# A change to a kernel

A Trainium2 kernel in raw Bass. Each change is traced through the code before it is run; then its result is given, and at the end why.

## The inputs

From the reference program:

~~~python
kernel_name = 'mk_metaformer_d1_conv_nhwc128_321da1'
~~~

The reference program's inputs, by name, type and shape:

~~~text
x: float32 [16, 128, 128, 128]
L0_conv_wq: float32 [128, 128]
L0_conv_bq: float32 [128]
L0_conv_wk: float32 [128, 128]
L0_conv_bk: float32 [128]
L0_conv_wv: float32 [128, 128]
L0_conv_bv: float32 [128]
L0_conv_wo: float32 [128, 128]
L0_conv_bo: float32 [128]
L0_conv_gamma: float32 [128]
L0_conv_beta: float32 [128]
L0_ffn_gate_w: float32 [64, 128]
L0_ffn_gate_b: float32 [64]
L0_ffn_weight1: float32 [64, 129, 512]
L0_ffn_weight2: float32 [64, 513, 128]
~~~

## The kernel

This version passes the check below. Parts that the changes do not touch are left out, as marked.

~~~python
from contextlib import ExitStack
import concourse.bass as bass
from concourse import mybir
F32 = mybir.dt.float32
U32 = mybir.dt.uint32
ALU = mybir.AluOpType
ACT = mybir.ActivationFunctionType
AX = mybir.AxisListType.X
P = 128
W = 128
TI = 4
NI = P // TI
IC = 4
NK = NI // IC
TC = TI * IC
CW = TC * W
IW = TI * W
XR = 4
NO = 3
HEADS = 8
E = 64
K = 8
EPS_C, EPS_O, EPS_T = 1e-6, 1e-5, 1e-5
SI = 8
NS = NI // SI
# ... lines 26 to 44 stand in the diff
    out_v = out.rearrange("b c h w -> c b (h w)")
    rows_v = out.rearrange("b c h w -> (b c h) w")
    with ExitStack() as ctx:
        def sb(name, shape, dt=F32):
            return ctx.enter_context(nc.sbuf_tensor(name, shape, dt))
        def bank(name):
            return ctx.enter_context(nc.psum_tensor(name, [P, 512], F32))
        def sem(name):
            return ctx.enter_context(nc.semaphore(name))
# ... lines 54 to 91 stand in the diff
        pos = sb("pos", [P, 2 * NS * K])
        hot = sb("hot", [P, K, 2 * NS * K])
        tok8 = sb("tok8", [P, K]); e8 = sb("e8", [P, K]); eL = sb("eL", [P, 2, NS])
        sm = sb("sm", [P, 2 + 2 * NS])
        top8 = sb("top8", [P, K])
        TV = sb("TV", [P, NB * 4])
        TK = sb("TK", [P, NB * 4])
# ... lines 99 to 114 left out
        EQ = place(0, NB, 4, P)
        D = place(0, 2, 4, P)
        first = place(0, 2, 4, P)
        before = place(0, P)
        fold = place(0, E)
        FW = place(0, 2, 4, E)
# ... lines 121 to 131 left out
        V = place(1, 2, 4, W)
        CS = 4
        C = place(1, CS, 4, W)
        WR = 8
        wring = place(1, WR, 2 * HID)
# ... lines 137 to 153 stand in the diff
        s_rows = [sem(f"s_rows{i}") for i in range(4)]; s_sc = [sem(f"s_sc{i}") for i in range(CS)]
        s_w = [sem(f"s_w{i}") for i in range(WR)]
        tnames = ("rowf idx diag row eq fst nf idxs rbn rvar rln rr wv cen fw pmm p_done "
                  "bt btc h hb ht o ot xt v cmm c").split()
        R_ = {n: sem("r_" + n) for n in tnames}
        def val(b):
            c, it = b
            return c if it is None else it * 2 + c
        def cnt(b, per, extra):
            c, it = b
            base = c * per + extra
            return base if it is None else it * (2 * per) + base
        def item(b, t, lag, per=1):
            c, it = b
            off, i = divmod(t - lag, NI)
# ... lines 169 to 174 stand in the diff
            return n if it is None and rest == 0 and 0 <= n < NB else None
        def wait(eng, s, value):
            if not (isinstance(value, int) and value <= 0):
                eng.wait_ge(s, value)
        def dma_uses(b, extra=0):
            c, it = b
# ... lines 181 to 192 stand in the diff
        def utile(b, i, j):
            o = (i % IC) * IW + j * W
            return U[:, b[0] % 2, i // IC, o:o + W]
        def pair(ap, n):
            return ap[:, 2 * n * W:(2 * n + 2) * W].rearrange("p (h w) -> p w h", h=2)
        NCONST = 16 * 11
# ... lines 199 to 206 stand in the diff
            sp.dma_start(bet[:, :], beta.rearrange("(a n) -> a n", a=1).to_broadcast([P, W])).then_inc(s_const, 16)
            sp.dma_start(gwn[:, 0, :], gate_w).then_inc(s_const, 16)
            for g in range(2):
                sp.dma_start(gb2[g * E:(g + 1) * E, :], gate_b.rearrange("(e a) -> e a", a=1)).then_inc(s_const, 16)
            def body(b):
# ... lines 212 to 218 stand in the diff
                    if r := item(b, t, L_STORE, IC):
                        a, k = r
                        n = a[0] % 2 * NK + k
                        wait(sp, s_acc[n], dma_uses(a))
                        bv = val(a)
# ... lines 224 to 230 stand in the diff
            sp.dma_start(b1s, w1[:, W, :]).then_inc(s_bias, 16)
            sp.dma_start(b2s, w2[:, HID, :]).then_inc(s_bias, 16)
            def weights(e, n, s, first):
                if not first:
# ... lines 235 to 243 left out
            for q in range(CS):
                sp.wait_ge(s_sc[q], 64 * (NB // CS))
        @block.gpsimd
        def _(pool):
            gp = nc.gpsimd
# ... lines 249 to 254 stand in the diff
            hd = P // HEADS
            mv = mask[:, :].rearrange("p (h d) -> p h d", d=hd)
            gp.affine_select(out=mv, in_=mv, compare_op=ALU.is_ge, fill=-1e30, base=0,
                             pattern=[[-hd, HEADS], [0, hd]], channel_multiplier=1).then_inc(s_iota, 1)
            for g in range(2):
                pv = pick[:, g, :].rearrange("p (r e) -> p r e", r=2)
                gp.affine_select(out=pv, in_=pv, compare_op=ALU.not_equal, fill=1.0, base=-g * E,
                                 pattern=[[0, 2], [-1, E]], channel_multiplier=1).then_inc(s_iota, 1)
            pool.wait_ge(s_iota, 7)
            gp.affine_select(out=mv, in_=mv, compare_op=ALU.is_ge, fill=-1e30, base=hd - 1,
                             pattern=[[hd, HEADS], [0, hd]], channel_multiplier=-1).then_inc(s_iota, 1)
# ... lines 266 to 279 stand in the diff
                    gp.memset(before, 1.0).then_inc(s_prep, 1)
                    gp.memset(allone, 1.0).then_inc(s_prep, 1)
                    gp.iota(boff, pattern=[[HW, NB]], base=0, channel_multiplier=0,
                            allow_small_or_imprecise_dtypes=True).then_inc(s_prep, 1)
                    pool.wait_ge(s_prep, 3)
                    gp.affine_select(out=before, in_=before, compare_op=ALU.is_gt, fill=0.0,
                                     base=0, pattern=[[-1, P]], channel_multiplier=1).then_inc(s_prep, 1)
                pool.wait_ge(R_["idx"], n + 1)
                wait(pool, R_["rbn"], n - 3)
                for j in range(4):
                    gp.indirect_dma_start(out=R[:, n, j, :], out_offset=None, in_=rows_v,
                                          in_offset=bass.IndirectOffsetOnAxis(ap=idx[:, n, j:j + 1], axis=0),
# ... lines 292 to 323 stand in the diff
            for g in range(0, NB, CS):
                for j in range(4):
                    for n in range(g, g + CS):
                        q = n % CS
# ... lines 328 to 331 left out
                        gp.indirect_dma_start(out=rows_v,
                                              out_offset=bass.IndirectOffsetOnAxis(ap=idxs[:, n, j:j + 1], axis=0),
                                              in_=C[:, q, j, :], in_offset=None,
                                              bounds_check=NB * P * P - 1, oob_is_err=False,
                                              compute_op=ALU.add).then_inc(s_sc[q], 16)
        @block.scalar
# ... lines 338 to 343 stand in the diff
                        a, i = r
                        act.wait_ge(S["tru"], cnt(a, NI, i + 1))
                        wait(act, S["gram"], cnt(a, NI, i - 1))
                        sc.activation(UT[:, i % 2, :], T0[:, :], ACT.Copy).then_inc(S["ut_ready"], 1)
# ... lines 348 to 388 stand in the diff
                        act.wait_ge(S["seg_nm"], cnt(a, NS, s + 1))
                        sc.activation(LTS[:, s % 2, :], LTS[:, s % 2, :], ACT.Exp, bias=NM[:, a[0] % 2, s:s + 1],
                                      accum_out=CD[:, a[0] % 2, 2 * NS * K + s:2 * NS * K + s + 1]).then_inc(S["seg_exp"], 1)
                    if (r := item(b, t, S_ATT, NI)):
                        a, _ = r
# ... lines 394 to 396 left out
                    if (r := item(b, t, S_TEXP, NI)):
                        a, _ = r
# ... lines 399 to 415 left out
            for n in range(NB):
                act.wait_ge(R_["cmm"], n + 1)
                wait(act, s_sc[n % CS], n // CS * 64)
                sc.activation(C[:, n % CS, :, :].rearrange("p j w -> p (j w)"), O[n % 2][:, :], ACT.Copy).then_inc(R_["c"], 1)
        @block.tensor
        def _(pe):
# ... lines 422 to 443 stand in the diff
                        pe.wait_ge(S["ut_ready"], cnt(a, NI, i + 1))
                        if i == 0:
# ... lines 446 to 459 stand in the diff
                        pe.wait_ge(S["seg_exp"], cnt(a, NS, NS))
                        c, it = a
                        pe.wait_ge(S["mt_ready"], cnt(a, 1, 2 if it is not None else min(2, NB - c)))
                        n = 2 * NS * K + NS
# ... lines 464 to 478 stand in the diff
                        pe.wait_ge(S["a1s"], cnt(a, 1, 1))
                        te.matmul(MB[:, 0:P], wT[:, 0, :], A1s[:, :], start=True, stop=False)
                        te.matmul(MB[:, 0:P], bqk[:, 0, :], hbk[:, :], start=False, stop=True).then_inc(S["att"], 1)
                    if (r := item(b, t, S_WP, NI)):
                        a, _ = r
                        pe.wait_ge(S["p_ready"], cnt(a, 1, 1))
                        te.matmul(MB[:, 0:P], At[:, :], wT[:, 2, :], start=True, stop=True).then_inc(S["wp"], 1)
# ... lines 486 to 529 stand in the diff
                        te.matmul((G, O[2])[n % 2][:, :], allone, D[:, n % 2, :, :].rearrange("p j w -> p (j w)"),
                                  start=True, stop=True).then_inc(R_["row"], 1)
                    if (n := late(b, t, S_POOL + 1)) is not None:
                        pe.wait_ge(R_["fw"], n + 1)
                        wait(pe, R_["p_done"], n - 1)
                        for j in range(4):
                            last = te.matmul(O[n % 2][:, 0:E], R[:, n, j, :], FW[:, n % 2, j, :], start=(j == 0), stop=(j == 3))
# ... lines 537 to 545 left out
            def hidden(n, s, uses):
                pe.wait_ge(s_w[s], uses)
                for c in range(HC):
                    last = te.matmul((G, O[2])[s % 2][:, c * NB:(c + 1) * NB], wring[:, s, c * P:(c + 1) * P],
                                     PT[:, bass.ds(n, 1), :], start=True, stop=True)
                last.then_inc(R_["h"], 1)
            def output(n, s):
                pe.wait_ge(R_["ht"], n + 1)
                wait(pe, R_["ot"], n - 1)
                for c in range(HC):
                    last = te.matmul((T0, T1)[s % 2][:, 0:NB], wring[:, s, HID + c * P:HID + (c + 1) * P],
# ... lines 557 to 571 left out
            for n in range(NB):
# ... lines 573 to 577 left out
                for j in range(4):
                    last = te.matmul(O[n % 2][:, j * P:(j + 1) * P], EQ[:, n, j, :], V[:, n % 2, j, :], start=True, stop=True)
                last.then_inc(R_["cmm"], 1)
        @block.vector
        def _(dve):
# ... lines 583 to 589 left out
            link(ve.tensor_scalar(hbk[:, :], bqk[:, 1, :], float(HW), None, ALU.mult))
            link(ve.tensor_reduce(gws[:, 0:1], gwn[:, 0, :], AX, ALU.add))
            link(ve.tensor_scalar(gws[:, 1:2], gws[:, 0:1], 1.0 / W, None, ALU.mult))
            ve.tensor_scalar(gwn[:, 1, :], gwn[:, 0, :], gws[:, 1:2], None, ALU.subtract).then_inc(s_setup, 1)
# ... lines 594 to 623 stand in the diff
                        n = 2 * NS * K + NS
                        mv = MB[:, 0:2 * n].rearrange("p (g n) -> p g n", g=2)
                        ve.tensor_copy(XV[:, :, :], mv[:, :, 0:NS * K])
                        ve.tensor_copy(XT[:, :, :], mv[:, :, NS * K:2 * NS * K])
                        ve.tensor_copy(XS[:, :, :], mv[:, :, 2 * NS * K:n]).then_inc(S["crossed"], 1)
# ... lines 629 to 636 left out
                        dve.wait_ge(S["t1"], cnt(a, 4, 2))
                        ve.tensor_copy(tpf[:, :], tp[:, :]).then_inc(S["t1"], 1)
                        dve.wait_ge(S["t1"], cnt(a, 4, 3))
# ... lines 640 to 650 stand in the diff
                        ve.tensor_copy(A1s[:, :], MB[:, 0:P]).then_inc(S["a1s"], 1)
                    if (r := item(b, t, S_ATT, NI)):
                        a, _ = r
                        dve.wait_ge(S["att"], cnt(a, 1, 1))
                        ve.scalar_tensor_tensor(At[:, :], MB[:, 0:P], SCALE, mask[:, :], ALU.mult, ALU.add).then_inc(S["att_s"], 1)
                        dve.wait_ge(S["att_s"], cnt(a, 1, 1))
                        ve.tensor_reduce(mx[:, 0:1], At[:, :], AX, ALU.max, negate=True).then_inc(S["nmx"], 1)
                    if (r := item(b, t, S_ATT + 1, NI)):
                        a, _ = r
# ... lines 660 to 662 left out
                        ve.tensor_scalar(At[:, :], At[:, :], mx[:, 2:3], None, ALU.mult).then_inc(S["p_ready"], 1)
                    if (r := item(b, t, S_WP, NI)):
                        a, _ = r
                        dve.wait_ge(S["wp"], cnt(a, 1, 1))
                        ve.tensor_copy(WPs[:, :], MB[:, 0:P]).then_inc(S["wps"], 1)
                    if (r := item(b, t, S_MT, NI)):
# ... lines 669 to 681 stand in the diff
                        if i % IC == 0:
# ... lines 683 to 719 stand in the diff
                        ve.max(CD[:, q, s * K:(s + 1) * K], LTS[:, s % 2, :]).then_inc(S["seg_v"], 1)
                    if (r := item(b, t, L_MAXI, SI)):
                        a, s = r
# ... lines 723 to 725 left out
                        ve.max_index(CI[:, q, s * K:(s + 1) * K], CD[:, q, s * K:(s + 1) * K], LTS[:, s % 2, :]).then_inc(S["seg_i"], 1)
                        ve.tensor_scalar(NM[:, q, s:s + 1], CD[:, q, s * K:s * K + 1], -1.0, None, ALU.mult).then_inc(S["seg_nm"], 1)
                    if (r := item(b, t, S_CAND, NI)):
                        a, _ = r
# ... lines 730 to 740 stand in the diff
                        M = 2 * NS * K
                        dve.wait_ge(S["t1"], cnt(a, 4, 4))
                        xt = XT[:, :, :].rearrange("p g n -> p (g n)").unsqueeze(1).to_broadcast([P, K, M])
                        ve.tensor_tensor(hot[:, :, :], hot[:, :, :], xt, ALU.mult).then_inc(S["t2"], 1)
                        dve.wait_ge(S["t2"], cnt(a, 5, 1))
                        ve.tensor_reduce(tok8[:, :], hot[:, :, :], AX, ALU.add).then_inc(S["t2"], 1)
                    if (r := item(b, t, S_FIN, NI)):
                        a, _ = r
# ... lines 749 to 756 left out
                        bv = val(a)
                        for g in range(2):
                            h = slice(g * E, (g + 1) * E)
                            ve.tensor_scalar(TV[h, bass.ds(bv * 4, 4)], e8[h, g * 4:g * 4 + 4], sm[h, 1:2], None, ALU.mult)
                            last = ve.tensor_copy(TK[h, bass.ds(bv * 4, 4)], tok8[h, g * 4:g * 4 + 4])
# ... lines 762 to 770 left out
                    if (n := late(b, t, S_POOL)) is not None:
# ... lines 772 to 775 left out
                        for m in range(2):
                            last = ve.bn_stats(stR[:, q, 2 * m:2 * m + 2, :].rearrange("p n s -> p (n s)"),
# ... lines 778 to 784 left out
                        ve.tensor_tensor(wvb[:, q, :], TV[:, n * 4:n * 4 + 4], rR[:, q, :], ALU.mult).then_inc(R_["wv"], 1)
# ... lines 786 to 848 left out
~~~

## The check

Each version is built for the chip and then run in the instruction-level simulator with its race detector on. The run must end, and the outputs must be finite and agree with the reference within bounds. A version can fail by a data race, a semaphore race, a deadlock, NaN or inf, wrong values, a read of memory that it has not written, or a refusal by the build. The simulator fills memory that was never written with NaN and refuses most reads of bytes that still belong to an earlier tile.

## Change 1, to the kernel above

~~~diff
--- before.py
+++ after.py
@@ -26,19 +26,18 @@
 SW = SI * TI // 2 * P
 HID = 512
 HC = HID // P
-L_LOAD, L_BNA, L_STA, L_U, L_TRU, L_UT, L_GRAM = 0, 6, 10, 11, 17, 18, 19
-S_MUT, S_G, S_A1, S_ATT, S_WP, S_MT = 49, 51, 52, 53, 55, 56
-L_MY, L_BNO, L_N, L_GB = 57, 58, 59, 60
-L_BNZ, L_STZ, L_STORE = 67, 71, 66
-L_TRZ, L_ZT, L_LOG, L_SC, L_TR2, L_LTE = 70, 71, 72, 73, 73, 74
-L_MAX, L_MAXI, L_EXP = 82, 86, 87
-S_CAND, S_CROSS, S_TOP, S_TEXP, S_FIN = 111, 112, 112, 114, 115
-S_GATH, S_POOL, STEP = 70, 72, 1
+L_LOAD, L_BNA, L_RA, L_NMU, L_U, L_TRU, L_UT, L_GRAM = 0, 6, 10, 11, 12, 14, 15, 16
+S_G, S_A1, S_ATT, S_WP, S_MT = 48, 50, 51, 53, 54
+L_MY, L_BNO, L_RO, L_Y, L_BETA, L_ACC = 55, 56, 57, 59, 60, 64
+L_BNZ, L_STORE, L_RZ, L_ZN = 67, 67, 71, 72
+L_TRZ, L_ZT, L_LOG, L_LTE = 73, 74, 75, 76
+L_MAX, L_MAXI, L_EXP = 85, 87, 88
+S_CAND, S_CROSS, S_TOP, S_TEXP, S_FIN = 112, 113, 114, 115, 116
+S_GATH, S_POOL, STEP = 71, 73, 1
 def program(nc, x, wq, bq, wk, bk, wv, wo, gamma, beta, gate_w, gate_b, w1, w2, out):
     NB = x.shape[0]
     HW = x.shape[2] * x.shape[3]
     SCALE = float(HW) ** -0.5
-    LOOP0, LOOPS = 4, (NB - 4) // 2
     LAST = NB + 3
     assert LAST * NI > S_FIN + (NB - 1) * NI and LAST * NI > NB * NI + S_POOL + STEP * (NB - 1)
     x_v = x.rearrange("b c h w -> c b (h w)")
@@ -54,38 +53,38 @@
         U = sb("U", [P, 2, NK, CW])
         xa = sb("xa", [P, XR, CW])
         UT = sb("UT", [P, 2, IW])
-        zT = sb("zT", [P, 2, IW])
-        Ls = sb("Ls", [P, 2, TI * E])
+        zT = sb("zT", [P, 3, IW])
+        zn = sb("zn", [P, 2, IW])
         LTS = sb("LTS", [P, 2, SW])
         ident = sb("ident", [P, P])
         pick = sb("pick", [P, 2, P])
         gam = sb("gam", [P, W])
         bet = sb("bet", [P, W])
         mask = sb("mask", [P, P])
-        nat = sb("nat", [P, 4, P])
+        wvn = sb("wvn", [P, P])
         wT = sb("wT", [P, 3, P])
         bqk = sb("bqk", [1, 2, P])
         hbk = sb("hbk", [1, P])
         gwn = LTS[0:E, 0, 0:2 * W].rearrange("p (n w) -> p n w", n=2)
+        nat = LTS[:, 1, 0:3 * P].rearrange("p (n f) -> p n f", n=3)
         gws = sb("gws", [E, 2])
         gwT = sb("gwT", [P, E])
         gb2 = sb("gb2", [P, 1])
         stA = sb("stA", [P, 2, TC, 3])
-        vA = sb("vA", [P, TC]); sA = sb("sA", [P, TC]); rA = sb("rA", [P, 2, TC])
-        MU = sb("MU", [P, 2, P])
-        MUT = sb("MUT", [P, 2, P])
-        Gs = sb("Gs", [P, P]); A1s = sb("A1s", [P, P]); At = sb("At", [P, P])
-        WPs = sb("WPs", [P, P])
+        sA = sb("sA", [P, TC]); rA = sb("rA", [P, 2, TC]); nA = sb("nA", [P, 2, TC])
+        eps = sb("eps", [P, 3])
+        Gs = sb("Gs", [P, P]); A1s = sb("A1s", [P, P])
+        At, WPs = Gs, A1s
         mx = sb("mx", [P, 3])
         MT = sb("MT", [P, 2, P])
-        stO = sb("stO", [P, 2, TI, 3])
-        vO = sb("vO", [P, 2, TI]); sO = sb("sO", [P, 2, TI]); rO = sb("rO", [P, 2, TI]); mO = sb("mO", [P, 2, TI])
+        stO = sb("stO", [P, 2, 2 * TI, 3])
+        sO = sb("sO", [P, 2 * TI]); rO = sb("rO", [P, 2, 2 * TI])
         stZ = sb("stZ", [P, 2, TC, 3])
-        vZ = sb("vZ", [P, TC]); sZ = sb("sZ", [P, TC]); rZ = sb("rZ", [P, 2, TC])
+        sZ = sb("sZ", [P, TC]); rZ = sb("rZ", [P, 2, TC])
         CD = sb("CD", [P, 2, 2 * NS * K + NS])
         CI = sb("CI", [P, 2, NS * K], U32)
         NM = sb("NM", [P, 2, NS])
-        ci = sb("ci", [P, 2, NS * K], U32)
+        ci = sb("ci", [P, 3, NS * K], U32)
         soff = sb("soff", [P, NS * K])
         XV = sb("XV", [P, 2, NS * K]); XT = sb("XT", [P, 2, NS * K]); XS = sb("XS", [P, 2, NS])
         tv = sb("tv", [P, K]); tp = sb("tp", [P, K], U32); tpf = sb("tpf", [P, K]); ng = sb("ng", [P, 1])
@@ -137,17 +136,16 @@
         R = xa[:, :, :].rearrange("p a (b j w) -> p (a b) j w", j=4, w=W)
         w1v = w1.rearrange("e d h -> d e h")
         w2v = w2[:, 0:HID, :].rearrange("e (c p) o -> p e c o", p=P)
-        T0, T1, G, LM, LT = (bank(n) for n in ("T0", "T1", "G", "LM", "LT"))
+        T0, T1, G, MB, LT = (bank(n) for n in ("T0", "T1", "G", "MB", "LT"))
         O = [bank(f"O{i}") for i in range(NO)]
-        L, MB = LM[:, 0:TI * E], LM[:, TI * E:512]
-        s_const = sem("s_const"); s_iota = sem("s_iota"); s_setup = sem("s_setup"); s_wtp = sem("s_wtp"); s_wtc = sem("s_wtc")
+        s_const = sem("s_const"); s_iota = sem("s_iota"); s_eps = sem("s_eps"); s_setup = sem("s_setup"); s_wtp = sem("s_wtp"); s_wtc = sem("s_wtc")
         s_x = [sem(f"s_x{i}") for i in range(XR)]
         s_acc = [sem(f"s_acc{i}") for i in range(2 * NK)]
         s_store = [sem(f"s_store{i}") for i in range(2 * NK)]
         s_setup_dve = sem("s_setup_dve")
-        names = ("a_bn a_var a_ln a_rstd a_mu u_ready tru ut_ready gram mut muts g g_copied a1 a1s att att_s "
-                 "nmx pexp prs p_ready wp wps mt mt_ready my o_bn o_var o_ln o_r o_rs n_done pool_g gb "
-                 "z_bn z_var z_ln z_r trz zt_ready lg l_scaled tr2 lt_done seg_v seg_i seg_nm seg_exp "
+        names = ("a_bn a_ln a_rstd a_nmu u_ready tru ut_ready gram g_copied a1 a1s att att_s "
+                 "nmx pexp prs p_ready wp wps mt mt_ready my o_bn o_ln o_r scaled y gb "
+                 "z_bn z_ln z_r zn trz zt_ready lg lt_done seg_v seg_i seg_nm seg_exp "
                  "tick c1 cand cross crossed t1 t2 texp fin").split()
         S = {n: sem("s_" + n) for n in names}
         s_tail = sem("s_tail"); s_prep = sem("s_prep"); s_bias = sem("s_bias")
@@ -169,6 +167,9 @@
             if it is None and not 0 <= c + off < NB:
                 return None
             return ((c + off, it), i // per) if i % per == 0 else None
+        def pair_of(b, t, lag):
+            r = item(b, t, lag)
+            return (r[0], r[1] // 2) if r and r[1] % 2 == 1 else None
         def late(b, t, start):
             c, it = b
             n, rest = divmod((c - NB) * NI + t - start, STEP)
@@ -181,12 +182,7 @@
             base = 16 * (c // 2 + 1 + extra)
             return base if it is None else it * 16 + base
         def bodies(eng, body):
-            for c in range(LOOP0):
-                body((c, None))
-            with eng.Fori(0, LOOPS) as it:
-                body((LOOP0, it))
-                body((LOOP0 + 1, it))
-            for c in range(NB, LAST):
+            for c in range(LAST):
                 body((c, None))
         def chunk(b, k):
             return U[:, b[0] % 2, k, :]
@@ -199,8 +195,9 @@
         block = ctx.enter_context(nc.Block())
         @block.sync
         def _(sp):
-            for i, w in enumerate((wq, wk, wv, wo)):
+            for i, w in enumerate((wq, wk, wo)):
                 sp.dma_start(nat[:, i, :], w).then_inc(s_const, 16)
+            sp.dma_start(wvn[:, :], wv).then_inc(s_const, 16)
             sp.dma_start(bqk[:, 0, :], bq.rearrange("(a n) -> a n", a=1)).then_inc(s_const, 16)
             sp.dma_start(bqk[:, 1, :], bk.rearrange("(a n) -> a n", a=1)).then_inc(s_const, 16)
             sp.dma_start(gam[:, :], gamma.rearrange("(a n) -> a n", a=1).to_broadcast([P, W])).then_inc(s_const, 16)
@@ -212,7 +209,7 @@
                 for t in range(NI):
                     if r := item(b, t, L_LOAD, IC):
                         a, k = r
-                        wait(sp, S["u_ready"], cnt(a, NK, k - XR + 1))
+                        wait(sp, S["u_ready"], cnt(a, NI, IC * (k - XR + 1)))
                         bv = val(a)
                         sp.dma_start(xa[:, k % XR:k % XR + 1, :],
                                      x_v[:, bass.ds(bv, 1), k * CW:(k + 1) * CW]).then_inc(s_x[k % XR], 16)
@@ -224,7 +221,7 @@
                         sp.dma_start(out_v[:, bass.ds(bv, 1), k * CW:(k + 1) * CW],
                                      U[:, a[0] % 2, k:k + 1, :]).then_inc(s_store[n], 16)
             bodies(sp, body)
-            sp.wait_ge(S["trz"], NB * NI)
+            sp.wait_ge(S["zn"], NB * NI)
             for n in range(2 * NK):
                 sp.wait_ge(s_store[n], 16 * (NB // 2))
             sp.sem_inc(s_tail, 1)
@@ -249,6 +246,8 @@
             gp.memset(ident[:, :], 0.0).then_inc(s_iota, 1)
             gp.memset(mask[:, :], 0.0).then_inc(s_iota, 1)
             gp.memset(pick[:, :, :], 0.0).then_inc(s_iota, 1)
+            for n, e in enumerate((EPS_C, EPS_O, EPS_T)):
+                gp.memset(eps[:, n:n + 1], e).then_inc(s_eps, 1)
             pool.wait_ge(s_iota, 3)
             gp.affine_select(out=ident[:, :], in_=ident[:, :], compare_op=ALU.not_equal, fill=1.0, base=0,
                              pattern=[[-1, P]], channel_multiplier=1).then_inc(s_iota, 1)
@@ -266,14 +265,16 @@
             for g in range(2):
                 pool.wait_ge(s_iota, 8 + g)
                 gp.iota(soff[g * E:(g + 1) * E, :].rearrange("p (s k) -> p s k", k=K),
-                        pattern=[[2 * SI * TI // 2, NS], [0, K]], base=g, channel_multiplier=0,
+                        pattern=[[SI * TI, NS], [0, K]], base=g * TI, channel_multiplier=0,
                         allow_small_or_imprecise_dtypes=True).then_inc(s_iota, 1)
             pool.wait_ge(s_iota, 10)
             gp.iota(pos[:, :], pattern=[[1, 2 * NS * K]], base=0, channel_multiplier=0,
                     allow_small_or_imprecise_dtypes=True).then_inc(s_iota, 1)
             pool.wait_ge(s_const, NCONST)
-            gam_b = gam[:, :].unsqueeze(1).to_broadcast([P, 2 * TI, W])
-            bet_b = bet[:, :].unsqueeze(1).to_broadcast([P, 2 * TI, W])
+            bet_b = bet[:, :].unsqueeze(1).to_broadcast([P, TI, W])
+            def rows(a, i):
+                o = i % IC * IW
+                return chunk(a, i // IC)[:, o:o + IW].rearrange("p (h w) -> p h w", w=W)
             def gather(n):
                 if n == 0:
                     pool.wait_ge(s_tail, 1)
@@ -292,32 +293,39 @@
                                           ).then_inc(s_rows[n % 4], 16)
             def body(b):
                 for t in range(NI):
-                    if r := item(b, t, L_U, IC):
+                    if r := item(b, t, L_NMU, IC):
                         a, k = r
                         pool.wait_ge(S["a_rstd"], cnt(a, NK, k + 1))
-                        wait(pool, S["trz"], cnt(a, NI, IC * k + IC - 2 * NI))
-                        wait(pool, s_store[a[0] % 2 * NK + k], dma_uses(a, -1))
-                        gp.tensor_tensor(chunk(a, k).rearrange("p (h w) -> p h w", w=W),
-                                         xa[:, k % XR, :].rearrange("p (h w) -> p h w", w=W),
-                                         rA[:, k % 2, :].unsqueeze(2).to_broadcast([P, TC, W]),
-                                         ALU.mult).then_inc(S["u_ready"], 1)
-                    if r := item(b, t, L_GB):
-                        a, i = r
-                        if i % 2 == 1:
-                            p = i // 2
-                            pool.wait_ge(S["n_done"], cnt(a, NI, i + 1))
-                            o = p % 2 * 2 * IW
-                            v = chunk(a, i // IC)[:, o:o + 2 * IW].rearrange("p (h w) -> p h w", w=W)
-                            gp.tensor_tensor(v, v, gam_b, ALU.mult).then_inc(S["pool_g"], 1)
-                            pool.wait_ge(S["pool_g"], cnt(a, NI // 2, p + 1))
-                            gp.tensor_tensor(v, v, bet_b, ALU.add).then_inc(S["gb"], 1)
-                            if p % 2 == 1:
-                                k = i // IC
-                                pool.wait_ge(S["gb"], cnt(a, NI // 2, p + 1))
-                                bv = val(a)
-                                gp.dma_start(U[:, a[0] % 2, k:k + 1, :],
-                                             x_v[:, bass.ds(bv, 1), k * CW:(k + 1) * CW],
-                                             accum_op=ALU.add).then_inc(s_acc[a[0] % 2 * NK + k], 16)
+                        wait(pool, S["u_ready"], cnt(a, NI, IC * (k - 1)))
+                        gp.tensor_tensor(nA[:, k % 2, :], stA[:, k % 2, :, 1], rA[:, k % 2, :], ALU.mult).then_inc(S["a_nmu"], 1)
+                        pool.wait_ge(S["a_nmu"], cnt(a, 2 * NK, 2 * k + 1))
+                        gp.tensor_scalar(nA[:, k % 2, :], nA[:, k % 2, :], -1.0, None, ALU.mult).then_inc(S["a_nmu"], 1)
+                    if r := item(b, t, L_BETA):
+                        a, i = r
+                        pool.wait_ge(S["y"], cnt(a, NI, i + 1))
+                        gp.tensor_tensor(rows(a, i), rows(a, i), bet_b, ALU.add).then_inc(S["gb"], 1)
+                    if r := item(b, t, L_Y):
+                        a, i = r
+                        pool.wait_ge(S["scaled"], cnt(a, NI, i + 1))
+                        pool.wait_ge(S["o_r"], cnt(a, NI // 2, i // 2 + 1))
+                        gp.tensor_tensor(rows(a, i), rows(a, i),
+                                         rO[:, i // 2 % 2, i % 2 * TI:(i % 2 + 1) * TI].unsqueeze(2).to_broadcast([P, TI, W]),
+                                         ALU.mult).then_inc(S["y"], 1)
+                    if r := item(b, t, L_ACC, IC):
+                        a, k = r
+                        pool.wait_ge(S["gb"], cnt(a, NI, IC * k + IC))
+                        bv = val(a)
+                        gp.dma_start(U[:, a[0] % 2, k:k + 1, :],
+                                     x_v[:, bass.ds(bv, 1), k * CW:(k + 1) * CW],
+                                     accum_op=ALU.add).then_inc(s_acc[a[0] % 2 * NK + k], 16)
+                    if r := item(b, t, L_ZN):
+                        a, i = r
+                        k = i // IC
+                        pool.wait_ge(S["z_r"], cnt(a, NK, k + 1))
+                        wait(pool, S["trz"], cnt(a, NI, i - 1))
+                        gp.tensor_tensor(zn[:, i % 2, :].rearrange("p (h w) -> p h w", w=W), rows(a, i),
+                                         rZ[:, k % 2, i % IC * TI:(i % IC + 1) * TI].unsqueeze(2).to_broadcast([P, TI, W]),
+                                         ALU.mult).then_inc(S["zn"], 1)
                     if (n := late(b, t, S_GATH)) is not None:
                         gather(n)
             bodies(pool, body)
@@ -338,6 +346,7 @@
         def _(act):
             sc = nc.scalar
             sc.preload_act_table_set("natural_log_exp_and_others")
+            act.wait_ge(s_eps, 3)
             def body(b):
                 for t in range(NI):
                     if r := item(b, t, L_UT):
@@ -348,41 +357,48 @@
                     if r := item(b, t, L_ZT):
                         a, i = r
                         act.wait_ge(S["trz"], cnt(a, NI, i + 1))
-                        wait(act, S["lg"], cnt(a, NI, i - 1))
-                        sc.activation(zT[:, i % 2, :], T1[:, :], ACT.Copy).then_inc(S["zt_ready"], 1)
-                    if r := item(b, t, L_BNO):
-                        a, i = r
-                        act.wait_ge(S["o_var"], cnt(a, NI, i + 1))
-                        sc.activation(sO[:, i % 2, :], vO[:, i % 2, :], ACT.Ln).then_inc(S["o_ln"], 1)
-                        act.wait_ge(S["o_ln"], cnt(a, NI, i + 1))
-                        sc.activation(rO[:, i % 2, :], sO[:, i % 2, :], ACT.Exp, scale=-0.5).then_inc(S["o_r"], 1)
-                    if r := item(b, t, L_LTE):
-                        a, i = r
-                        act.wait_ge(S["tr2"], cnt(a, NI, i + 1))
-                        s = i // SI
-                        if i % SI == 0:
+                        wait(act, S["lg"], cnt(a, NI // 2, (i - 3) // 2 + 1 if i >= 3 else (0, 0, -1)[i]))
+                        sc.activation(zT[:, i % 3, :], T1[:, :], ACT.Copy).then_inc(S["zt_ready"], 1)
+                    if r := pair_of(b, t, L_LTE):
+                        a, p = r
+                        act.wait_ge(S["lg"], cnt(a, NI // 2, p + 1))
+                        s = p // (SI // 2)
+                        if p % (SI // 2) == 0:
                             wait(act, S["seg_exp"], cnt(a, NS, s - 1))
-                        o = i % SI * TI * E
-                        sc.activation(LTS[:, s % 2, o:o + TI * E], LT[:, 0:TI * E], ACT.Identity,
+                        o = p % (SI // 2) * IW
+                        sc.activation(LTS[:, s % 2, o:o + IW], LT[:, :], ACT.Identity,
                                       bias=gb2[:, 0:1]).then_inc(S["lt_done"], 1)
-                    if r := item(b, t, L_N):
-                        a, i = r
-                        act.wait_ge(S["o_rs"], cnt(a, NI, i + 1))
+                    if r := pair_of(b, t, L_RO):
+                        a, p = r
+                        act.wait_ge(S["o_bn"], cnt(a, NI, 2 * p + 2))
+                        sc.activation(sO[:, :], stO[:, p % 2, :, 2], ACT.Ln, scale=1.0 / W, bias=eps[:, 1:2]).then_inc(S["o_ln"], 1)
+                        act.wait_ge(S["o_ln"], cnt(a, NI // 2, p + 1))
+                        wait(act, S["y"], cnt(a, NI, 2 * p - 2))
+                        sc.activation(rO[:, p % 2, :], sO[:, :], ACT.Exp, scale=-0.5).then_inc(S["o_r"], 1)
+                    if r := item(b, t, L_RA, IC):
+                        a, k = r
+                        act.wait_ge(S["a_bn"], cnt(a, NI, IC * k + IC))
+                        sc.activation(sA[:, :], stA[:, k % 2, :, 2], ACT.Ln, scale=1.0 / W, bias=eps[:, 0:1]).then_inc(S["a_ln"], 1)
+                        act.wait_ge(S["a_ln"], cnt(a, NK, k + 1))
+                        wait(act, S["a_nmu"], cnt(a, 2 * NK, 2 * (k - 1)))
+                        sc.activation(rA[:, k % 2, :], sA[:, :], ACT.Exp, scale=-0.5).then_inc(S["a_rstd"], 1)
+                    if r := item(b, t, L_U):
+                        a, i = r
+                        k = i // IC
+                        act.wait_ge(S["a_nmu"], cnt(a, 2 * NK, 2 * k + 2))
+                        wait(act, S["zn"], cnt(a, NI, i + 1 - 2 * NI))
+                        wait(act, s_store[a[0] % 2 * NK + k], dma_uses(a, -1))
                         for j in range(TI):
-                            last = sc.activation(utile(a, i, j), O[i % NO][:, j * W:(j + 1) * W], ACT.Identity,
-                                                 scale=rO[:, i % 2, j:j + 1], bias=mO[:, i % 2, j:j + 1])
-                        last.then_inc(S["n_done"], 1)
-                    if r := item(b, t, L_STA, IC):
+                            h = i % IC * TI + j
+                            last = sc.activation(utile(a, i, j), xa[:, k % XR, h * W:(h + 1) * W], ACT.Identity,
+                                                 scale=rA[:, k % 2, h:h + 1], bias=nA[:, k % 2, h:h + 1])
+                        last.then_inc(S["u_ready"], 1)
+                    if r := item(b, t, L_RZ, IC):
                         a, k = r
-                        act.wait_ge(S["a_var"], cnt(a, NK, k + 1))
-                        sc.activation(sA[:, :], vA[:, :], ACT.Ln).then_inc(S["a_ln"], 1)
-                        act.wait_ge(S["a_ln"], cnt(a, NK, k + 1))
-                        sc.activation(rA[:, k % 2, :], sA[:, :], ACT.Exp, scale=-0.5).then_inc(S["a_rstd"], 1)
-                    if r := item(b, t, L_STZ, IC):
-                        a, k = r
-                        act.wait_ge(S["z_var"], cnt(a, NK, k + 1))
-                        sc.activation(sZ[:, :], vZ[:, :], ACT.Ln).then_inc(S["z_ln"], 1)
+                        act.wait_ge(S["z_bn"], cnt(a, NI, IC * k + IC))
+                        sc.activation(sZ[:, :], stZ[:, k % 2, :, 2], ACT.Ln, scale=1.0 / W, bias=eps[:, 2:3]).then_inc(S["z_ln"], 1)
                         act.wait_ge(S["z_ln"], cnt(a, NK, k + 1))
+                        wait(act, S["zn"], cnt(a, NI, IC * (k - 1)))
                         sc.activation(rZ[:, k % 2, :], sZ[:, :], ACT.Exp, scale=-0.5).then_inc(S["z_r"], 1)
                     if r := item(b, t, L_EXP, SI):
                         a, s = r
@@ -422,22 +438,43 @@
             te = nc.tensor
             pe.wait_ge(s_iota, 7)
             pe.wait_ge(s_const, NCONST)
-            for n, i in enumerate((0, 1, 3)):
-                last = te.transpose(T0[:, n * P:(n + 1) * P], nat[:, i, :], ident[:, :])
+            for n in range(3):
+                last = te.transpose(T0[:, n * P:(n + 1) * P], nat[:, n, :], ident[:, :])
             last.then_inc(s_wtp, 1)
             pe.wait_ge(s_setup, 1)
-            te.transpose(L[:, 0:E], gwn[:, 1, :], ident[0:E, 0:E]).then_inc(s_wtp, 1)
+            te.transpose(MB[:, 0:E], gwn[:, 1, :], ident[0:E, 0:E]).then_inc(s_wtp, 1)
             pe.wait_ge(s_wtc, 2)
             def product(a, i):
                 if i == 0:
                     pe.wait_ge(S["mt_ready"], cnt(a, 1, 1))
-                wait(pe, S["n_done"], cnt(a, NI, i - NO + 1 if i >= NO else i - 1))
+                wait(pe, S["scaled"], cnt(a, NI, i - NO + 1 if i >= NO else (-1, 0, -2)[i]))
                 o = i % IC * IW
                 te.matmul(O[i % NO][:, :], MT[:, a[0] % 2, :], chunk(a, i // IC)[:, o:o + IW],
                           start=True, stop=True).then_inc(S["my"], 1)
             def body(b):
                 for t in range(NI):
-                    if (r := item(b, t, L_MY)) and r[1] >= 2:
+                    if r := pair_of(b, t, L_LOG):
+                        a, p = r
+                        pe.wait_ge(S["zt_ready"], cnt(a, NI, 2 * p + 2))
+                        wait(pe, S["lt_done"], cnt(a, NI // 2, p))
+                        for g in range(2):
+                            last = te.matmul(LT[g * E:(g + 1) * E, :], gwT[:, :], zT[:, (2 * p + g) % 3, :], start=True, stop=True)
+                        last.then_inc(S["lg"], 1)
+                    if r := item(b, t, L_TRU):
+                        a, i = r
+                        pe.wait_ge(S["u_ready"], cnt(a, NI, i + 1))
+                        wait(pe, S["ut_ready"], cnt(a, NI, i))
+                        for j in range(TI):
+                            last = te.transpose(T0[:, j * W:(j + 1) * W], utile(a, i, j), ident[:, :])
+                        last.then_inc(S["tru"], 1)
+                    if r := item(b, t, L_TRZ):
+                        a, i = r
+                        pe.wait_ge(S["zn"], cnt(a, NI, i + 1))
+                        wait(pe, S["zt_ready"], cnt(a, NI, i))
+                        for j in range(TI):
+                            last = te.transpose(T1[:, j * W:(j + 1) * W], zn[:, i % 2, j * W:(j + 1) * W], ident[:, :])
+                        last.then_inc(S["trz"], 1)
+                    if r := item(b, t, L_MY):
                         product(*r)
                     if r := item(b, t, L_GRAM):
                         a, i = r
@@ -446,14 +483,8 @@
                             wait(pe, S["g_copied"], cnt(a, 1, 0))
                         for j in range(TI):
                             v = UT[:, i % 2, j * W:(j + 1) * W]
-                            last = te.matmul(G[:, 0:P], v, v, start=(i == 0 and j == 0), stop=False)
+                            last = te.matmul(G[:, 0:P], v, v, start=(i == 0 and j == 0), stop=(i == NI - 1 and j == TI - 1))
                         last.then_inc(S["gram"], 1)
-                        if i == NI - 1:
-                            pe.wait_ge(S["muts"], cnt(a, 1, 1))
-                            te.matmul(G[:, 0:P], MUT[:, 1, :], MUT[:, 0, :], start=False, stop=True).then_inc(S["g"], 1)
-                    if any(item(b, t, stage, NI) for stage in (S_CROSS, S_MUT, S_A1, S_ATT, S_WP, S_MT)):
-                        if r := item(b, t - 1, L_LOG):
-                            pe.wait_ge(S["l_scaled"], cnt(r[0], NI, r[1] + 1))
                     if (r := item(b, t, S_CROSS, NI)):
                         a, _ = r
                         pe.wait_ge(S["cand"], cnt(a, 1, 1))
@@ -464,15 +495,11 @@
                         for g in range(2):
                             last = te.matmul(MB[:, g * n:(g + 1) * n], pick[:, g, :], CD[:, a[0] % 2, :], start=True, stop=True)
                         last.then_inc(S["cross"], 1)
-                    if (r := item(b, t, S_MUT, NI)):
-                        a, _ = r
-                        pe.wait_ge(S["a_mu"], cnt(a, NK, NK))
+                    if (r := item(b, t, S_A1, NI)):
+                        a, _ = r
+                        pe.wait_ge(S["g_copied"], cnt(a, 1, 1))
                         wait(pe, S["crossed"], cnt(a, 1, -1))
                         wait(pe, S["mt_ready"], cnt(a, 1, 0))
-                        te.transpose(MB[:, 0:P], MU[:, a[0] % 2, :], ident[:, :]).then_inc(S["mut"], 1)
-                    if (r := item(b, t, S_A1, NI)):
-                        a, _ = r
-                        pe.wait_ge(S["g_copied"], cnt(a, 1, 1))
                         te.matmul(MB[:, 0:P], Gs[:, :], wT[:, 1, :], start=True, stop=True).then_inc(S["a1"], 1)
                     if (r := item(b, t, S_ATT, NI)):
                         a, _ = r
@@ -486,44 +513,7 @@
                     if (r := item(b, t, S_MT, NI)):
                         a, _ = r
                         pe.wait_ge(S["wps"], cnt(a, 1, 1))
-                        te.matmul(MB[:, 0:P], nat[:, 2, :], WPs[:, :], start=True, stop=True).then_inc(S["mt"], 1)
-                    if r := item(b, t, L_TRU):
-                        a, i = r
-                        if i % IC == 0:
-                            pe.wait_ge(S["u_ready"], cnt(a, NK, i // IC + 1))
-                        wait(pe, S["ut_ready"], cnt(a, NI, i))
-                        for j in range(TI):
-                            last = te.transpose(T0[:, j * W:(j + 1) * W], utile(a, i, j), ident[:, :])
-                        last.then_inc(S["tru"], 1)
-                    if r := item(b, t, L_TR2):
-                        a, i = r
-                        pe.wait_ge(S["l_scaled"], cnt(a, NI, i + 1))
-                        wait(pe, S["lt_done"], cnt(a, NI, i))
-                        for j in range(TI // 2):
-                            last = te.transpose(LT[:, j * P:(j + 1) * P], Ls[:, i % 2, j * P:(j + 1) * P], ident[:, :])
-                        last.then_inc(S["tr2"], 1)
-                    if r := item(b, t, L_LOG):
-                        a, i = r
-                        pe.wait_ge(S["zt_ready"], cnt(a, NI, i + 1))
-                        wait(pe, S["l_scaled"], cnt(a, NI, i))
-                        for stage, read in ((S_CROSS, "crossed"), (S_MUT, "muts"), (S_A1, "a1s"), (S_ATT, "att_s"),
-                                            (S_WP, "wps"), (S_MT, "mt_ready")):
-                            if m := item(b, t, stage, NI):
-                                pe.wait_ge(S[read], cnt(m[0], 1, 1))
-                        for j in range(TI):
-                            last = te.matmul(L[:, j * E:(j + 1) * E], zT[:, i % 2, j * W:(j + 1) * W], gwT[:, :],
-                                             start=True, stop=True)
-                        last.then_inc(S["lg"], 1)
-                    if r := item(b, t, L_TRZ):
-                        a, i = r
-                        if i % IC == 0:
-                            pe.wait_ge(s_acc[a[0] % 2 * NK + i // IC], dma_uses(a))
-                        wait(pe, S["zt_ready"], cnt(a, NI, i))
-                        for j in range(TI):
-                            last = te.transpose(T1[:, j * W:(j + 1) * W], utile(a, i, j), ident[:, :])
-                        last.then_inc(S["trz"], 1)
-                    if (r := item(b, t, L_MY)) and r[1] < 2:
-                        product(*r)
+                        te.matmul(MB[:, 0:P], wvn[:, :], WPs[:, :], start=True, stop=True).then_inc(S["mt"], 1)
                     if (n := late(b, t, S_POOL)) is not None:
                         pe.wait_ge(R_["diag"], n + 1)
                         wait(pe, R_["eq"], n - 1)
@@ -594,30 +584,26 @@
             dve.wait_ge(s_wtp, 1)
             ve.tensor_copy(wT[:, :, :], T0[:, 0:3 * P].rearrange("p (n f) -> p n f", n=3)).then_inc(s_wtc, 1)
             dve.wait_ge(s_wtp, 2)
-            ve.tensor_copy(gwT[:, :], L[:, 0:E]).then_inc(s_wtc, 1)
+            ve.tensor_copy(gwT[:, :], MB[:, 0:E]).then_inc(s_wtc, 1)
             dve.wait_ge(s_iota, 11)
             def body(b):
                 for t in range(NI):
                     if (r := item(b, t, S_G, NI)):
                         a, _ = r
-                        dve.wait_ge(S["g"], cnt(a, 1, 1))
+                        dve.wait_ge(S["gram"], cnt(a, NI, NI))
                         ve.tensor_copy(Gs[:, :], G[:, 0:P]).then_inc(S["g_copied"], 1)
                     if r := item(b, t, L_BNO):
                         a, i = r
                         dve.wait_ge(S["my"], cnt(a, NI, i + 1))
+                        wait(dve, S["o_ln"], cnt(a, NI // 2, i // 2 - 1))
+                        o = i % IC * IW
                         for n in range(TI // 2):
-                            last = ve.bn_stats(stO[:, i % 2, 2 * n:2 * n + 2, :].rearrange("p n s -> p (n s)"), pair(O[i % NO], n))
+                            h = i % 2 * TI + 2 * n
+                            last = ve.bn_stats(stO[:, i // 2 % 2, h:h + 2, :].rearrange("p n s -> p (n s)"), pair(O[i % NO], n))
                         last.then_inc(S["o_bn"], 1)
-                        dve.wait_ge(S["o_bn"], cnt(a, NI, i + 1))
-                        ve.tensor_scalar(vO[:, i % 2, :], stO[:, i % 2, :, 2], 1.0 / W, EPS_O, ALU.mult, ALU.add).then_inc(S["o_var"], 1)
-                    if r := item(b, t, L_SC):
-                        a, i = r
-                        dve.wait_ge(S["lg"], cnt(a, NI, i + 1))
-                        wait(dve, S["tr2"], cnt(a, NI, i - 1))
-                        ve.tensor_tensor(Ls[:, i % 2, :].rearrange("p (h e) -> p h e", e=E),
-                                         L[:, 0:TI * E].rearrange("p (h e) -> p h e", e=E),
-                                         rZ[:, i // IC % 2, i % IC * TI:(i % IC + 1) * TI].unsqueeze(2).to_broadcast([P, TI, E]),
-                                         ALU.mult).then_inc(S["l_scaled"], 1)
+                        ve.tensor_tensor(chunk(a, i // IC)[:, o:o + IW].rearrange("p (h w) -> p h w", w=W),
+                                         O[i % NO][:, :].rearrange("p (h w) -> p h w", w=W),
+                                         gam[:, :].unsqueeze(1).to_broadcast([P, TI, W]), ALU.mult).then_inc(S["scaled"], 1)
                     if (r := item(b, t, S_TOP, NI)):
                         a, _ = r
                         dve.wait_ge(S["cross"], cnt(a, 1, 1))
@@ -640,11 +626,6 @@
                         M = 2 * NS * K
                         ve.tensor_tensor(hot[:, :, :], pos[:, :].unsqueeze(1).to_broadcast([P, K, M]),
                                          tpf[:, :].unsqueeze(2).to_broadcast([P, K, M]), ALU.is_equal).then_inc(S["t1"], 1)
-                    if (r := item(b, t, S_MUT, NI)):
-                        a, _ = r
-                        dve.wait_ge(S["mut"], cnt(a, 1, 1))
-                        ve.tensor_copy(MUT[:, 0, :], MB[:, 0:P])
-                        ve.tensor_scalar(MUT[:, 1, :], MB[:, 0:P], -float(W), None, ALU.mult).then_inc(S["muts"], 1)
                     if (r := item(b, t, S_A1, NI)):
                         a, _ = r
                         dve.wait_ge(S["a1"], cnt(a, 1, 1))
@@ -669,13 +650,6 @@
                         a, _ = r
                         dve.wait_ge(S["mt"], cnt(a, 1, 1))
                         ve.tensor_copy(MT[:, a[0] % 2, :], MB[:, 0:P]).then_inc(S["mt_ready"], 1)
-                    if r := item(b, t, L_STA + 1, IC):
-                        a, k = r
-                        dve.wait_ge(S["a_rstd"], cnt(a, NK, k + 1))
-                        ve.tensor_tensor(MU[:, a[0] % 2, k * TC:(k + 1) * TC], stA[:, k % 2, :, 1], rA[:, k % 2, :], ALU.mult).then_inc(S["a_mu"], 1)
-                    if r := item(b, t, L_STZ + 1, IC):
-                        a, k = r
-                        dve.wait_ge(S["z_r"], cnt(a, NK, k + 1))
                     if r := item(b, t, L_BNA):
                         a, i = r
                         k = i // IC
@@ -683,37 +657,25 @@
                             c, it = a
                             base = 16 * (2 * c + k // XR + 1)
                             dve.wait_ge(s_x[k % XR], base if it is None else it * 64 + base)
-                            wait(dve, S["a_mu"], cnt(a, NK, k - 1))
+                            wait(dve, S["a_nmu"], cnt(a, 2 * NK, 2 * (k - 1)))
                         for n in range(TI // 2):
                             j = i % IC * TI + 2 * n
                             last = ve.bn_stats(stA[:, k % 2, j:j + 2, :].rearrange("p n s -> p (n s)"), pair(xa[:, k % XR, :], j // 2))
                         last.then_inc(S["a_bn"], 1)
-                    if r := item(b, t, L_STA, IC):
-                        a, k = r
-                        dve.wait_ge(S["a_bn"], cnt(a, NI, IC * k + IC))
-                        wait(dve, S["u_ready"], cnt(a, NK, k - 1))
-                        ve.tensor_scalar(vA[:, :], stA[:, k % 2, :, 2], 1.0 / W, EPS_C, ALU.mult, ALU.add).then_inc(S["a_var"], 1)
-                    if r := item(b, t, L_BNO):
-                        a, i = r
-                        dve.wait_ge(S["o_r"], cnt(a, NI, i + 1))
-                        ve.scalar_tensor_tensor(mO[:, i % 2, :], stO[:, i % 2, :, 1], -1.0, rO[:, i % 2, :], ALU.mult, ALU.mult).then_inc(S["o_rs"], 1)
                     if r := item(b, t, L_BNZ):
                         a, i = r
                         k = i // IC
                         if i % IC == 0:
                             dve.wait_ge(s_acc[a[0] % 2 * NK + k], dma_uses(a))
+                            wait(dve, S["z_ln"], cnt(a, NK, k - 1))
                         for n in range(TI // 2):
                             j = i % IC * TI + 2 * n
                             last = ve.bn_stats(stZ[:, k % 2, j:j + 2, :].rearrange("p n s -> p (n s)"), pair(chunk(a, k), j // 2))
                         last.then_inc(S["z_bn"], 1)
-                    if r := item(b, t, L_STZ, IC):
-                        a, k = r
-                        dve.wait_ge(S["z_bn"], cnt(a, NI, IC * k + IC))
-                        ve.tensor_scalar(vZ[:, :], stZ[:, k % 2, :, 2], 1.0 / W, EPS_T, ALU.mult, ALU.add).then_inc(S["z_var"], 1)
                     if r := item(b, t, L_MAX, SI):
                         a, s = r
                         q = a[0] % 2
-                        dve.wait_ge(S["lt_done"], cnt(a, NI, SI * s + SI))
+                        dve.wait_ge(S["lt_done"], cnt(a, NI // 2, (SI * s + SI) // 2))
                         if s == 0:
                             wait(dve, S["cross"], cnt(a, 1, -1))
                         dve.sem_inc(S["tick"], 1)
@@ -730,11 +692,14 @@
                         q = a[0] % 2
                         dve.wait_ge(S["seg_i"], cnt(a, NS, NS))
                         ve.tensor_scalar(ci[:, 0, :], CI[:, q, :], P - 1, 7, ALU.bitwise_and, ALU.logical_shift_left)
-                        ve.tensor_scalar(ci[:, 1, :], CI[:, q, :], 7, 1, ALU.logical_shift_right, ALU.logical_shift_left).then_inc(S["c1"], 1)
-                        dve.wait_ge(S["c1"], cnt(a, 2, 1))
+                        ve.tensor_scalar(ci[:, 1, :], CI[:, q, :], 7, None, ALU.logical_shift_right)
+                        ve.tensor_scalar(ci[:, 2, :], CI[:, q, :], 9, 2, ALU.logical_shift_right, ALU.logical_shift_left).then_inc(S["c1"], 1)
+                        dve.wait_ge(S["c1"], cnt(a, 3, 1))
                         tk = CD[:, q, NS * K:2 * NS * K]
                         ve.tensor_tensor(tk, ci[:, 0, :], ci[:, 1, :], ALU.add).then_inc(S["c1"], 1)
-                        dve.wait_ge(S["c1"], cnt(a, 2, 2))
+                        dve.wait_ge(S["c1"], cnt(a, 3, 2))
+                        ve.tensor_tensor(tk, tk, ci[:, 2, :], ALU.add).then_inc(S["c1"], 1)
+                        dve.wait_ge(S["c1"], cnt(a, 3, 3))
                         ve.tensor_tensor(tk, tk, soff[:, :], ALU.add).then_inc(S["cand"], 1)
                     if (r := item(b, t, S_TOP + 1, NI)):
                         a, _ = r
~~~

### Trace

1. Diff, hunk by hunk.
 - Lags are renumbered; `LOOP0`/`LOOPS` go.
 - SBUF: `zT` gets 3 slots, `zn`, `wvn`, `nA`, `eps` are new, `nat` moves onto `LTS[:,1,0:384]`, `At`/`WPs` alias `Gs`/`A1s`, `stO`/`rO` hold a pair, `ci` gets a third plane, and `Ls`, `MU`, `MUT`, `vA`, `vO`, `vZ`, `mO` go.
 - PSUM: `MB` gets its own bank and `L` goes. Semaphore names change.
 - `pair_of` is added; `bodies` is unrolled.
 - SP: wv goes to `wvn`, loads wait for per-tile `u_ready`, the tail waits for `zn`.
 - Pool: `eps`, `soff`, `nA`, `Y`, `BETA`, `ACC`, `ZN`. ACT: three rstd pairs, U, LTE by pair.
 - PE: reordered, logits straight into `LT`. DVE: gamma into U, removed variance ops, new token arithmetic.

2. Algebra. U becomes `x*rA + nA` with nA = -mean*rstd, so each row over w has mean 0. The Gram is then already centred, which stands in for the removed MUT product. O = M·U also has zero-mean rows, so `gam*O`, times rO, plus beta is a layer norm. `gwn` plane 1 is centred, so zn = z*rZ needs no mean. `Ln(scale=1/W, bias=eps)` on field 2 matches the old mult/add; eps columns 0, 1, 2 are C, O, T, used in that order. Values agree.

3. Token index. `LT[g*E:..]` holds tile 2p+g and column j*128+c. With idx = pp*512+j*128+c, the row is 8pp+4g+j. The code gives (idx&127)<<7, plus idx>>7 = 4pp+j, plus (idx>>9)<<2 = 4pp, plus soff = 32s+4g. The sum is right, and `c1` is counted by 3 in all printed waits.

4. Constants. SP issues 3+1+2+2+1+2 = 11 DMAs, equal to `NCONST`. `wT` takes nat 0, 1, 2 = wq, wk, wo, and the last product uses `wvn`. Could LTE overwrite `nat` early? LTE waits for `lg`, from PE matmuls issued after the transposes; the Trainium skill says matmuls complete in program order. Closed. `act.wait_ge(s_eps, 3)` covers eps.

5. Aliases. `At` is written after `att`, hence after A1 read Gs. `WPs` is written after `wp`, hence after A1s was read. The next Gs copy (lag 48+32) follows the DVE wait for `mt`. Closed.

6. Input chain, NI=32, NK=8. BNA of chunk k ends at 9+4k, RA 10+4k, NMU 11+4k, U 12+i. stA slot k%2 is reused after `a_nmu` 2(k-1), chunk k-2 finished; nA after `u_ready` 4(k-1), the same. xa is reloaded after u_ready 4(k-3), all four tiles of chunk k-4; k=0 of image c asks for 32c-12 = 20 tiles of image c-1, chunk 4, slot 0. U waits for `zn` of image c-2 item i (issued 32c+8+i, before 32c+12+i) and for `s_store`. The NMU second op waits for 2k+1.

7. Is the single `sA`/`sO`/`sZ` a race? Ln k writes after Exp k-1 reads, both on ACT; the read-after-write inside each pair has its wait on `*_ln`. The write behind an older read is covered by waits of ACT in between: for sA U's `a_nmu` wait, for sO the `tru` or `trz` wait of UT or ZT, for sZ ZT's `trz` wait. For rA, read by older U activations, UT's `tru` wait covers those reads, while Pool's read has the a_nmu wait.

8. Output chain. `scaled` waits in `product`: i=0 asks 32c-1 (item 30, O[0]); i=1 asks 32c (item 31, O[1]); i=2 asks 32c-2 (item 29, O[2]); i=3 asks 1. All right. BNO 56+i waits `o_ln` p-1; RO 58+2p waits o_bn 2p+2 (57+2p) and y 2p-2, the readers of rO slot p-2. Y 59+i, BETA 60+i with a wait on `y`, ACC 64+4k after beta item 4k+3 at 63+4k, STORE and BNZ 67+4k after `s_acc`. `scaled` overwrites the U tile after `my`, so PE has read it.

9. Gate chain. RZ 71+4k, ZN 72+i, TRZ 73+i, ZT 74+i, LOG 76+2p, LTE 77+2p. zn slot: `trz` i-1. zT modulo 3: i=3 needs pair 0 (76, ZT at 77); i=5 needs pair 1 (78, ZT at 79). At image start item 0 needs old item 30, pair 15, lg ≥16c: LOG issues at 32c+74, first in the PE body, and ZT(0) is at 32c+74. That LOG needs ZT(31) at 32c+73 and lt_done of pair 14 at 32c+73, so no cycle. Item 1 uses lg≥16c for old 31, and item 2 uses 16c-1 for old 29. stZ waits z_ln k-1, rZ waits zn 4(k-1).

10. LT. Two M=64 matmuls write partitions 0-63 and 64-127 of one bank, 512 columns each, legal; `lt_done` p protects reuse. LTS offset p%4*512 fills 2048 = SW. MAX at 85+8s needs pair 4s+3 at 83+8s. EXP 88+8s frees the slot for LTE by seg_exp s-1.

11. MB. Cross of image a at 32a+113 waits for mt_ready a+2; A1 of image a+2 at 32a+114 waits for crossed a+1, made by DVE TOP at 32a+114. TOP precedes A1 in the DVE body, and earlier G and BNO need PE work from t-1 and, for BNO, ACT's `o_ln` from an earlier step. No cycle.

12. Tail. The last ZN is at NB*32+71, before `gather(0)` in that same Pool body, so SP's `zn` wait can be met. ZN 31 needs TRZ 29 at +70, ahead of PE's `diag` wait at +73. zn transitively covers BNZ and U reads. LOG 15 at +74 waits behind that `diag`, but nothing needed for diag comes from it on the printed lines. The diag and idx producers are left out. FIN is at +84, and gather of NB-1 keeps its old distance of two steps.

13. Space. +2048 zT, +4096 zn, +512 wvn, −2048 nat, −2048 Ls, −2048 MU/MUT, −1024 aliases, a few hundred bytes of small tiles: about level. Banks are T0, T1, G, MB, LT and three O: eight.

14. Weighing. No certain fault appears. The riskiest new access is the three-slot `zT` write, closed by the `lg` wait with `(0, 0, -1)[i]`; some risk stays in the left-out tail lines. The forecast is a pass.

Verdict before the run: it passes the check (chance of passing: 85 in 100).

### Result

The version passed the check. It also gave the right result on a Trainium2 chip.

## Why change 1 passed

A near version deadlocked:

~~~text
DeadlockException: Deadlock detected!
simulate(): machine quiescent with 16 timeline(s) still parked — deadlock:
  core 0 I-16088: parked on SemWait { wait: SyncWait { sync_type: semaphore, id: 181, ant_name: Some("s_seg_nm"), wait_mode: sem_ge_imm, wait_value: Some(63), wait_reg: None }, receive_overhead_ns: 8 }
  core 0 I-27284: parked on SemWait { wait: SyncWait { sync_type: semaphore, id: 174, ant_name: Some("s_zn"), wait_mode: sem_ge_imm, wait_value: Some(512), wait_reg: None }, receive_overhead_ns: 12 }
[cut]
~~~

From that version to this one:

~~~diff
--- before.py
+++ after.py
@@ -34,5 +34,5 @@
 L_MAX, L_MAXI, L_EXP = 85, 87, 88
 S_CAND, S_CROSS, S_TOP, S_TEXP, S_FIN = 112, 113, 114, 115, 116
-S_GATH, S_POOL, STEP = 70, 72, 1
+S_GATH, S_POOL, STEP = 71, 73, 1
 def program(nc, x, wq, bq, wk, bk, wv, wo, gamma, beta, gate_w, gate_b, w1, w2, out):
     NB = x.shape[0]
~~~

It holds because the last normalised tile leaves Pool before the tail blocks Pool. SP now executes `sp.wait_ge(S["zn"], NB * NI)` before `sp.sem_inc(s_tail, 1)`, and `gather(0)` on Pool opens with `pool.wait_ge(s_tail, 1)`. Pool itself increments `zn`. The value 512 in the message gives NB = 16. With `L_ZN` = 72, item 31 of image 15 is issued at 480 + 31 + 72 = 583. With `S_GATH` = 71, `gather(0)` falls at 512 + 71 = 583 too, and in the Pool body the `L_ZN` block stands before `late(b, t, S_GATH)`.

The near version had `S_GATH` = 70, so `gather(0)` came at 582. Pool waited there for `s_tail`, SP waited for `zn` at 512, and the 512th increment stood behind the gather in Pool's own program. The message shows a wait for `s_zn` at 512 without naming its engine. SP's tail wait asks for that value, and so does PE's `L_TRZ` wait for item 31 of image 15, at step 584. Its instruction number, well above that of ACT's wait, makes PE's wait the likelier one. Both starve for the same missing increment. ACT's `s_seg_nm` at 63 is the exponential of segment 2 in image 15, likely a follow-on of DVE stopping on a left-out tail wait.

The old kernel let SP wait on `trz`, whose last increment at lag 70 fell at 512 + 69, before its gather at 512 + 70. The deciding rule is from the code: an engine may not wait for a signal that depends on its own later instruction.

The trace in hindsight. The forecast was right. Step 12 decided it: it put the last ZN at NB*32+71 and before `gather(0)` in the same Pool body, which is exactly the order that the near version broke. It did not say that the margin is zero steps, resting only on block order, and step 14 named the three-slot `zT` write as the riskiest access instead. Steps 12 and 14 left the producers of `diag` and `idx` open because those lines are left out; the simulator pass settles that the tail does not deadlock there, and the chip gave the right result in its run.

To carry over. When a tail's start signal is moved to a semaphore that the waiting engine itself increments, compute the step of the last increment and of the first tail wait, and where they are equal check the block order inside the body.
